# A change to a kernel

A Trainium2 kernel in Tile. Each change is traced through the code before it is run; then its result is given, and at the end why.

## The inputs

From the reference program:

~~~python
kernel_name = 'mk_seq_postln_d1_jaxref_r4_360aa1'
_drawn_inputs = setup_inputs
def setup_inputs(seed: int=0):
    np.random.seed(seed)
    _w = jnp.asarray
    def _L0_attn_setup():
        import math
        import jax, jax.numpy as jnp
        import numpy as np
        EPS_SUM = 1e-07
        EPS_NORM = 1e-12
        def _l2norm(x, axis):
            n = jnp.sqrt(jnp.sum(x * x, axis=axis, keepdims=True))
            return x / jnp.maximum(n, EPS_NORM)
        key = jax.random.key(seed)
        ks = jax.random.split(key, 5)
        b, N, C = (4, 1024, 256)
        x = jax.random.normal(ks[0], (b, N, C), dtype=jnp.float32)
        Wqkv = jax.random.normal(ks[1], (C, 3 * C), dtype=jnp.float32) / math.sqrt(C)
        bqkv = jax.random.normal(ks[2], (3 * C,), dtype=jnp.float32) * 0.01
        Wln = jax.random.normal(ks[3], (C, C), dtype=jnp.float32) / math.sqrt(C)
        bln = jax.random.normal(ks[4], (C,), dtype=jnp.float32) * 0.01
        return {'x': x, 'Wqkv': Wqkv, 'bqkv': bqkv, 'Wln': Wln, 'bln': bln}
    _L0_attn_in = _L0_attn_setup()
    def _L0_ffn_setup():
        import jax, jax.numpy as jnp
        import numpy as np
        B, S, D = (4, 1024, 256)
        E, H = (16, 128)
        key = jax.random.key(seed)
        k0, k1, k2, k3 = jax.random.split(key, 4)
        std = 1.0 / np.sqrt(D)
        input_tensor = jax.random.normal(k0, (B, S, D), dtype=jnp.float32)
        expert_sel = jax.random.normal(k1, (E, D), dtype=jnp.float32) * std
        keys = jax.random.normal(k2, (E, D, H), dtype=jnp.float32) * std
        values = jax.random.normal(k3, (E, H, D), dtype=jnp.float32) * (1.0 / np.sqrt(E * H))
        return {'input_tensor': input_tensor, 'expert_sel': expert_sel, 'keys': keys, 'values': values}
    _L0_ffn_in = _L0_ffn_setup()
    _d = {'L0_attn_x': _L0_attn_in['x'], 'L0_attn_Wqkv': _L0_attn_in['Wqkv'], 'L0_attn_bqkv': _L0_attn_in['bqkv'], 'L0_attn_Wln': _L0_attn_in['Wln'], 'L0_attn_bln': _L0_attn_in['bln'], 'L0_ffn_expert_sel': _L0_ffn_in['expert_sel'], 'L0_ffn_keys': _L0_ffn_in['keys'], 'L0_ffn_values': _L0_ffn_in['values']}
    _x0 = _d['L0_attn_x']
    _d['L0_attn_x'] = jax.random.normal(jax.random.fold_in(jax.random.key(seed), 1), (8, 1024, 256), dtype=_x0.dtype)
    del _x0
    return _d
def setup_inputs(seed=0):
    import zlib
    import numpy as np
    out = dict(_drawn_inputs(seed))
    spreads = {}
    factors = {'L0_attn_bln': 8.0}
    for name, (base, spread) in spreads.items():
        noise = np.random.default_rng([zlib.crc32(name.encode()), seed]).standard_normal(out[name].shape)
        drawn = base * np.exp(spread * noise) if base else spread * noise
        out[name] = jnp.asarray(drawn.astype(out[name].dtype))
    for name, factor in factors.items():
        out[name] = (out[name] * factor).astype(out[name].dtype)
    return out
~~~

## The kernel

This version passes the check below. Lines that stand in the diff are not repeated here, as marked.

~~~python
import math
from contextlib import ExitStack
import concourse.bass as bass
import concourse.tile as tile
from concourse import bass_isa, mybir
from concourse._compat import with_exitstack
F32 = mybir.dt.float32
FR = mybir.dt.float32r
AF = mybir.ActivationFunctionType
ALU = mybir.AluOpType
AX = mybir.AxisListType
ADD = bass_isa.ReduceOp.add
P = 128
D = 256
CH = 512
NE = 16
EPS_SUM = 1e-7
EPS_LN = 1e-5
LAG = 2
def f(ap):
    return ap.bitcast(F32)
@with_exitstack
def attn_ffn_kernel(ctx, tc, x, xT, wqkv, wvT, wln, bcols, bqkv, selT, keys, values, outT):
    nc = tc.nc
    NTOK = x.shape[0]
    NCHK = NTOK // CH
    SEQ = 1024
    PER_B = SEQ // CH
    const = ctx.enter_context(tc.tile_pool(name="const", bufs=1))
    sb = ctx.enter_context(tc.tile_pool(name="sb", bufs=1))
    ps = ctx.enter_context(tc.tile_pool(name="ps", bufs=1, space=bass.MemoryType.PSUM))
    dram = ctx.enter_context(tc.tile_pool(name="dram", bufs=2, space=bass.MemoryType.DRAM))
    nc.scalar.preload_act_table_set("natural_log_exp_and_others")
    def cst(val, nm):
        t = const.tile([P, 1], F32, tag=nm, name=nm)
        nc.vector.memset(t, val)
        return t
    c_zero = cst(0.0, "c_zero")
    c_eps = cst(EPS_SUM, "c_eps")
    c_20ln2 = cst(20.0 * math.log(2.0), "c_20ln2")
# ... lines 41 to 98 stand in the diff
        m = sb.tile([P, 4], F32, tag="tiny", name="cm", bufs=8)
        nc.vector.tensor_reduce(m[:, :n], src, AX.X, ALU.add)
        nc.vector.tensor_scalar(m[:, :n], m[:, :n], -1.0 / D, None, ALU.mult)
        for k in range(n):
# ... lines 103 to 110 stand in the diff
    nc.vector.tensor_reduce(bm, brow[:, :, :D], AX.X, ALU.add)
# ... lines 112 to 176 stand in the diff
            for j in range(2):
                tt = 2 * g + j
                tk = slice(tt * P, (tt + 1) * P)
                i = 0
                for k in range(2):
# ... lines 182 to 189 stand in the diff
            )
            for j in range(2):
                tt = 2 * g + j
                nc.scalar.activation(
                    k2[:, tt, :], k2[:, tt, :], AF.Square, bias=c_zero, accum_out=s[:, tt : tt + 1]
                )
            sg = s[:, 2 * g : 2 * g + 2]
            nc.vector.tensor_scalar(sg, sg, EPS_SUM, None, ALU.add)
            nc.vector.reciprocal(sg, sg)
            for j in range(2):
                tt = 2 * g + j
                nc.vector.tensor_scalar(k2[:, tt, :], k2[:, tt, :], s[:, tt : tt + 1], None, ALU.mult)
            nc.scalar.copy(kh[:, 2 * g : 2 * g + 2, :], kk)
# ... lines 203 to 213 stand in the diff
            if first:
                nc.gpsimd.tensor_tensor(acc[:, i, :], src[:, 0, :], src[:, 1, :], ALU.add)
# ... lines 216 to 221 stand in the diff
            i = 0
            for tt in range(4):
                dcol = slice(dt * P, (dt + 1) * P)
                for w, r in passes3(nh[c][:, tt, dcol], nl[c][:, tt, dcol], kh[:, tt, :], kl[:, tt, :]):
                    mm(pa[:, dt * D : (dt + 1) * D], w, r, i == 0, i == 11)
                    i += 1
# ... lines 228 to 258 stand in the diff
        nc.vector.tensor_scalar(kn, cs[:, 2:4], 1e-24, None, ALU.max)
        nc.scalar.activation(ky, kn, AF.Ln, bias=c_zero, scale=2.0**40)
        nc.scalar.activation(ky, ky, AF.Exp, bias=c_20ln2, scale=-0.5)
        nc.vector.scalar_tensor_tensor(ka, kn, -0.5, ky, ALU.mult, ALU.mult)
        nc.vector.tensor_tensor(ka, ka, ky, ALU.mult)
        nc.vector.scalar_tensor_tensor(ky, ka, 1.5, ky, ALU.add, ALU.mult)
        nc.vector.tensor_scalar(ky, ky, 1.0 / math.sqrt(SEQ), None, ALU.mult)
        pm = att_ps()
        h = sb.tile([P, 2, D], FR, tag="mh", name=f"mh{b}", bufs=1)
        l = sb.tile([P, 2, D], FR, tag="ml", name=f"ml{b}", bufs=1)
        mt = tmp2(f"mt{b}")
        for ct in range(2):
            cols = slice(ct * P, (ct + 1) * P)
            o = slice(ct * D, (ct + 1) * D)
            i = 0
            for k in range(2):
                for w, r in passes3(ah[:, k, cols], al[:, k, cols], wvlh[:, k, :], wvll[:, k, :]):
                    mm(pm[:, o], w, r, i == 0, i == 5)
                    i += 1
        for ct in range(2):
            o = slice(ct * D, (ct + 1) * D)
            nc.vector.scalar_tensor_tensor(
                mt[:, o], bvlbc, cs[:, ct : ct + 1], pm[:, o], ALU.mult, ALU.add
            )
            nc.vector.tensor_scalar(mt[:, o], mt[:, o], ky[:, ct : ct + 1], None, ALU.mult)
        mv = mt.rearrange("p (k c) -> p k c", k=2)
        nc.scalar.copy(h, mv)
# ... lines 286 to 297 stand in the diff
            ops = []
            for k in range(2):
                ops += passes3(wyh[:, k, cols], wyl[:, k, cols], xh[c][:, k, :], xl[c][:, k, :])
            for k in range(2):
# ... lines 302 to 377 stand in the diff
        mm(pb[:, :D], bvrep[:, k, :], wlc[:, k, :], k == 0, k == 1)
    bvlbc = const.tile([P, D], F32, tag="bvlbc", name="bvlbc")
    nc.vector.tensor_copy(bvlbc, pb[:, :D])
    for jt in range(2):
        for k in range(2):
            mm(
                pb[:, D + jt : D + jt + 1], wlc[:, k, jt * P : (jt + 1) * P],
                bc[:, 4 + k : 5 + k], k == 0, k == 1,
            )
    by = const.tile([P, 2], F32, tag="by", name="by")
    bls = const.tile([P, 1], F32, tag="bls", name="bls")
    blt = const.tile([P, 1], F32, tag="blt", name="blt")
    nc.vector.tensor_tensor(bls, bc[:, 6:7], bc[:, 7:8], ALU.add)
# ... lines 391 to 404 stand in the diff
    vwl = const.tile([P, NE, D], FR, tag="vwl", name="vwl")
    def load_expert_weights(g):
        es = slice(4 * g, 4 * g + 4)
        t = sb.tile([P, 4, 2, P], F32, tag="ld4", name=f"kst{g}", bufs=2)
        nc.sync.dma_start(out=t, in_=keys[es].rearrange("e (k p) h -> p e k h", p=P))
        nc.scalar.copy(kwh[:, es], t)
        nc.vector.tensor_tensor(kwl[:, es], t, f(kwh[:, es]), ALU.subtract)
        u = sb.tile([P, 4, D], F32, tag="ld4", name=f"vst{g}", bufs=2)
        nc.sync.dma_start(out=u, in_=values[es].rearrange("e h v -> h e v"))
# ... lines 414 to 425 stand in the diff
        sel = sb.tile([P, 1, CH], F32, tag="selb", name=f"selb{c}_{e}", bufs=4)
        nc.sync.dma_start(out=sel, in_=selt[c][e : e + 1, :].partition_broadcast(P))
        hp = ps.tile([P, CH], F32, tag="h", name=f"h{c}_{e}", bufs=3)
        i = 0
        for k in range(2):
            for w, r in passes3(kwh[:, e, k, :], kwl[:, e, k, :], ych[c][:, k, :], ycl[c][:, k, :]):
                mm(hp, w, r, i == 0, i == 5)
                i += 1
        nc.vector.scalar_tensor_tensor(hp, hp, 0.0, sel[:, 0, :], ALU.max, ALU.mult)
        a = sb.tile([P, CH], FR, tag="sh", name=f"sh{c}_{e}", bufs=2)
        b = sb.tile([P, CH], FR, tag="sl", name=f"sl{c}_{e}", bufs=2)
        nc.scalar.copy(a, hp)
        nc.vector.tensor_tensor(b, hp, f(a), ALU.subtract)
        sh[c, e], sl[c, e] = a, b
    def ffn2(c, e):
        if e == 0:
            wps[c] = [ps.tile([P, CH], F32, tag=f"w{v}", name=f"w{v}_{c}", bufs=1) for v in range(2)]
        a, b = sh.pop((c, e)), sl.pop((c, e))
        for v in range(2):
            cols = slice(v * P, (v + 1) * P)
            for i, (w, r) in enumerate(passes3(vwh[:, e, cols], vwl[:, e, cols], a, b)):
# ... lines 447 to 480 stand in the diff
        if i < len(work):
            c, e = work[i]
            if e == 0:
                if units is not None:
                    for _ in units:
                        pass
                units = att_units(c)
            ffn1(c, e)
            next(units, None)
        if i >= LAG:
            c2, e2 = work[i - LAG]
            ffn2(c2, e2)
            if e2 == NE - 1:
                finish(c2)
def kernel(**inputs):
    import numpy as np
    import concourse.bacc as bacc
    from concourse.bass_utils import run_bass_kernel_spmd
    g = {k[3:]: np.asarray(v) for k, v in inputs.items()}
    x = g["attn_x"]
    B, N, C = x.shape
    arrays = {
        "x": np.ascontiguousarray(x.reshape(B * N, C)),
        "xT": np.ascontiguousarray(x.reshape(B * N, C).T),
        "wqkv": np.ascontiguousarray(g["attn_Wqkv"]),
        "wvT": np.ascontiguousarray(g["attn_Wqkv"][:, 2 * C :].T),
        "wln": np.ascontiguousarray(g["attn_Wln"]),
        "bcols": np.ascontiguousarray(
            np.concatenate([g["attn_bqkv"], g["attn_bln"]]).reshape(8, P).T
        ),
        "bqkv": np.ascontiguousarray(g["attn_bqkv"]),
        "selT": np.ascontiguousarray(g["ffn_expert_sel"].T),
        "keys": np.ascontiguousarray(g["ffn_keys"]),
        "values": np.ascontiguousarray(g["ffn_values"]),
    }
    nc = bacc.Bacc("TRN2", target_bir_lowering=False, num_devices=1)
    args = [nc.dram_tensor(k, a.shape, mybir.dt.from_np(a.dtype), kind="ExternalInput").ap() for k, a in arrays.items()]
    o = nc.dram_tensor("outT", (C, B * N), F32, kind="ExternalOutput").ap()
    with tile.TileContext(nc, schedule_with_timeline_sim=True) as tc:
        attn_ffn_kernel(tc, *args, o)
    r = run_bass_kernel_spmd(nc, [arrays], core_ids=[0])
    return np.ascontiguousarray(r.results[0]["outT"].T).reshape(B, N, C)
~~~

## The check

Each version is built for the chip and then run in the instruction-level simulator with its race detector on. The run must end, and the outputs must be finite and agree with the reference within bounds. A version can fail by a data race, a semaphore race, a deadlock, NaN or inf, wrong values, a read of memory that it has not written, or a refusal by the build. The simulator fills memory that was never written with NaN and refuses most reads of bytes that still belong to an earlier tile. Tile gives a tile its slot at its first write; tiles of one tag take their slots in the order in which the code first writes them, while other ready work may be reordered; a deadlock over slots is found when the kernel is built.

## Change 1, to the kernel above

~~~diff
--- before.py
+++ after.py
@@ -41,58 +41,64 @@
     def att_ps():
         return ps.tile([P, CH], F32, tag="att", name="att", bufs=3)
     def tmp4(nm):
-        return sb.tile([P, 2, CH], F32, tag="t4", name=nm, bufs=4)
+        return sb.tile([P, 2, CH], F32, tag="t4", name=nm, bufs=6)
     def tmp2(nm):
-        return sb.tile([P, CH], F32, tag="t2", name=nm, bufs=4)
+        return sb.tile([P, CH], F32, tag="t2", name=nm, bufs=3)
     def mm(out, lhsT, rhs, start, stop):
         nc.tensor.matmul(out, lhsT, rhs, start=start, stop=stop)
     def passes3(ah, al, bh, bl):
         return [(ah, bh), (ah, bl), (al, bh)]
-    def colsum(sq, nm):
-        pre = tmp2(nm + "_pre")
-        nc.gpsimd.tensor_tensor(pre, sq[:, 0, :], sq[:, 1, :], ALU.add)
-        tot = tmp2(nm + "_tot")
-        nc.gpsimd.partition_all_reduce(tot, pre, P, ADD)
-        return tot
+    def colsum(sq, scr, fast):
+        if fast:
+            t = att_ps()
+            for k in range(2):
+                mm(t, ones, sq[:, k, :], k == 0, k == 1)
+            return t
+        nc.gpsimd.tensor_tensor(scr[:, 0, :], sq[:, 0, :], sq[:, 1, :], ALU.add)
+        nc.gpsimd.partition_all_reduce(scr[:, 1, :], scr[:, 0, :], P, ADD)
+        return scr[:, 1, :]
     def rsqrt_newton(v, y, n):
         a = tmp2("rs_a")
         nc.vector.scalar_tensor_tensor(a[:n], v, -0.5, y, ALU.mult, ALU.mult)
         nc.vector.tensor_tensor(a[:n], a[:n], y, ALU.mult)
         nc.vector.scalar_tensor_tensor(y, a[:n], 1.5, y, ALU.add, ALU.mult)
-    xh, xl, nh, nl = {}, {}, {}, {}
-    def load(c):
-        xf = sb.tile([P, 2, CH], F32, tag="ld4", name=f"xf{c}", bufs=2)
+    xf, xh, xl, nf, nh, nl = {}, {}, {}, {}, {}, {}
+    def fetch(c):
+        t = sb.tile([P, 2, CH], F32, tag="ld4", name=f"xf{c}", bufs=2)
         nc.sync.dma_start(
-            out=xf, in_=xT.rearrange("(k p) n -> p k n", p=P)[:, :, c * CH : (c + 1) * CH]
+            out=t, in_=xT.rearrange("(k p) n -> p k n", p=P)[:, :, c * CH : (c + 1) * CH]
         )
-        h = sb.tile([P, 2, CH], FR, tag="xh", name=f"xh{c}", bufs=3)
-        l = sb.tile([P, 2, CH], FR, tag="xl", name=f"xl{c}", bufs=3)
-        nc.scalar.copy(h, xf)
-        nc.gpsimd.tensor_tensor(l, xf, f(h), ALU.subtract)
+        xf[c] = t
+    def split_x(c, eng):
+        t = xf.pop(c)
+        h = sb.tile([P, 2, CH], FR, tag="xh", name=f"xh{c}", bufs=2)
+        l = sb.tile([P, 2, CH], FR, tag="xl", name=f"xl{c}", bufs=2)
+        nc.scalar.copy(h, t)
+        eng.tensor_tensor(l, t, f(h), ALU.subtract)
         xh[c], xl[c] = h, l
-    def load_nat(c):
-        xf = sb.tile([P, 4, D], F32, tag="ld4", name=f"nf{c}", bufs=2)
+    def fetch_nat(c):
+        t = sb.tile([P, 4, D], F32, tag="ld4", name=f"nf{c}", bufs=2)
         nc.sync.dma_start(
-            out=xf, in_=x[c * CH : (c + 1) * CH, :].rearrange("(t p) d -> p t d", p=P)
+            out=t, in_=x[c * CH : (c + 1) * CH, :].rearrange("(t p) d -> p t d", p=P)
         )
-        h = sb.tile([P, 4, D], FR, tag="nh", name=f"nh{c}", bufs=1)
-        l = sb.tile([P, 4, D], FR, tag="nl", name=f"nl{c}", bufs=1)
-        nc.scalar.copy(h, xf)
-        nc.gpsimd.tensor_tensor(l, xf, f(h), ALU.subtract)
+        nf[c] = t
+    def split_nat(c, eng, tags=("nh", "nl"), bufs=1):
+        t = nf.pop(c)
+        h = sb.tile([P, 4, D], FR, tag=tags[0], name=f"nh{c}", bufs=bufs)
+        l = sb.tile([P, 4, D], FR, tag=tags[1], name=f"nl{c}", bufs=bufs)
+        nc.scalar.copy(h, t)
+        eng.tensor_tensor(l, t, f(h), ALU.subtract)
         nh[c], nl[c] = h, l
-    load(0)
-    bc = const.tile([P, 8], F32, tag="bc", name="bc")
-    nc.sync.dma_start(out=bc, in_=bcols)
-    def stage(src):
-        t = sb.tile([P, 2, CH], F32, tag="ld4", name="stg", bufs=2)
+    def stage(src, nm):
+        t = tmp4(nm)
         v = t[:, :, :D]
         nc.sync.dma_start(out=v, in_=src)
         return v
-    def split(src, nm, shape, heng=None, leng=None):
+    def split(src, nm, shape):
         h = const.tile(shape, FR, tag=nm + "h", name=nm + "h")
         l = const.tile(shape, FR, tag=nm + "l", name=nm + "l")
         nc.scalar.copy(h, src)
-        (leng or nc.vector).tensor_tensor(l, src, f(h), ALU.subtract)
+        nc.vector.tensor_tensor(l, src, f(h), ALU.subtract)
         return h, l
     def center_rows(dst, src):
         n = src.shape[1]
@@ -103,8 +109,22 @@
             nc.vector.tensor_scalar(dst[:, k, :], src[:, k, :], m[:, k : k + 1], None, ALU.add)
     def wpart(i):
         return wqkv.rearrange("(k p) n -> p k n", p=P)[:, :, i * D : (i + 1) * D]
-    brow = sb.tile([P, 2, CH], F32, tag="ld4", name="brow", bufs=2)
+    sk_ = stage(wpart(1), "sk")
+    fetch(0)
+    brow = tmp4("brow")
     nc.sync.dma_start(out=brow[:, :, :D], in_=bqkv[: 2 * D].rearrange("(k n) -> k n", k=2).partition_broadcast(P))
+    bc = const.tile([P, 8], F32, tag="bc", name="bc")
+    nc.sync.dma_start(out=bc, in_=bcols)
+    sq_ = stage(wpart(0), "sq")
+    fetch_nat(0)
+    sl_ = stage(wln.rearrange("(k p) n -> p k n", p=P), "sl")
+    svT = stage(wvT.rearrange("(k p) n -> p k n", p=P), "svT")
+    fetch(1)
+    ones = const.tile([P, P], F32, tag="ones", name="ones")
+    nc.gpsimd.memset(ones, 1.0)
+    center_rows(sk_, sk_)
+    wkh, wkl = split(sk_, "wk", [P, 2, D])
+    split_x(0, nc.vector)
     bkbc = const.tile([P, 1, D], F32, tag="bkbc", name="bkbc")
     bq = const.tile([P, 2], F32, tag="bq", name="bq")
     bm = const.tile([P, 2], F32, tag="bm", name="bm")
@@ -112,65 +132,52 @@
     nc.vector.tensor_scalar(bm, bm, -1.0 / D, None, ALU.mult)
     nc.vector.tensor_scalar(bq, bc[:, 0:2], bm[:, 0:1], None, ALU.add)
     nc.vector.tensor_scalar(bkbc[:, 0, :], brow[:, 1, :D], bm[:, 1:2], None, ALU.add)
-    sq_ = stage(wpart(0))
-    center_rows(sq_, sq_)
-    wqh, wql = split(sq_, "wq", [P, 2, D])
-    sk_ = stage(wpart(1))
-    center_rows(sk_, sk_)
-    wkh, wkl = split(sk_, "wk", [P, 2, D])
     q2h, q2l = {}, {}
     ych, ycl, v1s = {}, {}, {}
     selt = {}
     accs, asb, mh, ml = {}, {}, {}, {}
-    def gen_q(c):
+    def gen_q(c, fast=False):
         pq = []
+        qs = tmp4(f"qs{c}")
+        scr = tmp4(f"qscr{c}")
         for ct in range(2):
             t = att_ps()
             cols = slice(ct * P, (ct + 1) * P)
-            i = 0
+            ops = []
             for k in range(2):
-                for w, r in passes3(wqh[:, k, cols], wql[:, k, cols], xh[c][:, k, :], xl[c][:, k, :]):
-                    mm(t, w, r, i == 0, i == 5)
-                    i += 1
-                    if i == 4 and ct == 0:
-                        yield
-            pq.append(t)
-            if ct == 0:
-                qs = tmp4("qs")
+                ops += passes3(wqh[:, k, cols], wql[:, k, cols], xh[c][:, k, :], xl[c][:, k, :])
+            for i, (w, r) in enumerate(ops):
+                mm(t, w, r, i == 0, i == 5)
             nc.scalar.activation(qs[:, ct, :], t, AF.Square, bias=bq[:, ct : ct + 1])
-            if ct == 0:
-                yield
-        tot = colsum(qs, "qt")
-        r = tmp2("qr")
+            yield
+        tot = colsum(qs, scr, fast)
+        r, e = scr[:, 0, :], scr[:, 1, :]
         nc.scalar.activation(r, tot, AF.Ln, bias=c_eps)
         nc.scalar.activation(r, r, AF.Exp, bias=c_zero, scale=-1.0)
-        nc.vector.scalar_tensor_tensor(tot, tot, EPS_SUM, r, ALU.add, ALU.mult)
-        nc.vector.scalar_tensor_tensor(r, tot, 2.0, r, ALU.subtract, ALU.mult, reverse0=True)
-        rb = r[:, None, :].to_broadcast([P, 2, CH])
-        nc.vector.tensor_tensor(qs, qs, rb, ALU.mult)
-        s2 = tmp4("s2")
-        nc.scalar.activation(s2, qs, AF.Square, bias=c_zero)
-        m = colsum(s2, "qn")
-        nc.vector.tensor_scalar(m, m, 1e-24, None, ALU.max)
-        y = tmp2("qy")
+        nc.vector.scalar_tensor_tensor(e, tot, EPS_SUM, r, ALU.add, ALU.mult)
+        nc.vector.scalar_tensor_tensor(r, e, 2.0, r, ALU.subtract, ALU.mult, reverse0=True)
+        nc.vector.tensor_tensor(qs, qs, scr[:, 0:1, :].to_broadcast([P, 2, CH]), ALU.mult)
+        nc.scalar.activation(scr, qs, AF.Square, bias=c_zero)
+        tot = colsum(scr, scr, fast)
+        m, y = scr[:, 1, :], scr[:, 0, :]
+        nc.vector.tensor_scalar(m, tot, 1e-24, None, ALU.max)
         nc.scalar.activation(y, m, AF.Ln, bias=c_zero, scale=2.0**40)
         nc.scalar.activation(y, y, AF.Exp, bias=c_20ln2, scale=-0.5)
         rsqrt_newton(m, y, P)
-        yb = y[:, None, :].to_broadcast([P, 2, CH])
-        nc.vector.tensor_tensor(qs, qs, yb, ALU.mult)
+        nc.vector.tensor_tensor(qs, qs, scr[:, 0:1, :].to_broadcast([P, 2, CH]), ALU.mult)
         h = sb.tile([P, 2, CH], FR, tag="q2h", name=f"q2h{c}", bufs=1)
         l = sb.tile([P, 2, CH], FR, tag="q2l", name=f"q2l{c}", bufs=1)
         nc.scalar.copy(h, qs)
-        nc.gpsimd.tensor_tensor(l, qs, f(h), ALU.subtract)
+        (nc.vector if fast else nc.gpsimd).tensor_tensor(l, qs, f(h), ALU.subtract)
         q2h[c], q2l[c] = h, l
-        yield
-    def gen_p(c):
+    k2s, k2h, k2l = {}, {}, {}
+    def gen_k(c, tags=("k2h", "k2l"), bufs=1):
         b = c // PER_B
         first = c % PER_B == 0
-        load_nat(c)
-        k2 = sb.tile([P, 4, D], F32, tag="t4", name=f"k2_{c}", bufs=4)
-        kh = sb.tile([P, 4, D], FR, tag="k2h", name=f"k2h{c}", bufs=1)
-        kl = sb.tile([P, 4, D], FR, tag="k2l", name=f"k2l{c}", bufs=1)
+        k2 = sb.tile([P, 4, D], F32, tag="t4", name=f"k2_{c}", bufs=6)
+        kh = sb.tile([P, 4, D], FR, tag=tags[0], name=f"k2h{c}", bufs=bufs)
+        kl = sb.tile([P, 4, D], FR, tag=tags[1], name=f"k2l{c}", bufs=bufs)
+        k2h[c], k2l[c] = kh, kl
         s = sb.tile([P, 4], F32, tag="tiny", name=f"ks{c}", bufs=8)
         for g in range(2):
             t = att_ps()
@@ -182,8 +189,6 @@
                     for w, r in passes3(xh[c][:, k, tk], xl[c][:, k, tk], wkh[:, k, :], wkl[:, k, :]):
                         mm(t[:, j * D : (j + 1) * D], w, r, i == 0, i == 5)
                         i += 1
-                if j == 0:
-                    yield
             kk = k2[:, 2 * g : 2 * g + 2, :]
             nc.vector.tensor_tensor(
                 kk, t.rearrange("p (j d) -> p j d", j=2), bkbc.to_broadcast([P, 2, D]), ALU.add
@@ -203,11 +208,12 @@
             nc.vector.tensor_tensor(
                 kl[:, 2 * g : 2 * g + 2, :], kk, f(kh[:, 2 * g : 2 * g + 2, :]), ALU.subtract
             )
-            yield
+            if g == 0:
+                yield
         if first:
             accs[b] = sb.tile([P, 2, D], F32, tag="acc", name=f"acc{b}", bufs=1)
         acc = accs[b]
-        ksq = sb.tile([P, 4, D], F32, tag="t4", name=f"ksq{c}", bufs=4)
+        ksq = sb.tile([P, 4, D], F32, tag="t4", name=f"ksq{c}", bufs=6)
         nc.scalar.activation(ksq, k2, AF.Square, bias=c_zero)
         for i, src in enumerate((k2, ksq)):
             nc.gpsimd.tensor_tensor(src[:, 0:2, :], src[:, 0:2, :], src[:, 2:4, :], ALU.add)
@@ -216,6 +222,10 @@
             else:
                 nc.gpsimd.tensor_tensor(src[:, 0, :], src[:, 0, :], src[:, 1, :], ALU.add)
                 nc.gpsimd.tensor_tensor(acc[:, i, :], acc[:, i, :], src[:, 0, :], ALU.add)
+        yield
+    def gen_a(c):
+        b = c // PER_B
+        kh, kl = k2h.pop(c), k2l.pop(c)
         pa = att_ps()
         n = 0
         for dt in range(2):
@@ -228,31 +238,34 @@
                     n += 1
                     if n % 8 == 0 and n < 24:
                         yield
-        if first:
+        if c % PER_B == 0:
             a = sb.tile([P, CH], F32, tag="asb", name=f"asb{b}", bufs=1)
             nc.scalar.copy(a, pa)
             asb[b] = a
         else:
-            a = asb[b]
-            nc.vector.tensor_tensor(a, pa, a, ALU.add)
+            nc.vector.tensor_tensor(asb[b], pa, asb[b], ALU.add)
         yield
-        if not first:
-            yield from gen_m(b)
-    def gen_m(b):
+    def gen_m(b, fast=False):
         a = asb[b]
         ah = sb.tile([P, 2, D], FR, tag="k2h", name=f"ah{b}", bufs=1)
         al = sb.tile([P, 2, D], FR, tag="k2l", name=f"al{b}", bufs=1)
         av = a.rearrange("p (k c) -> p k c", k=2)
         nc.scalar.copy(ah, av)
         nc.vector.tensor_tensor(al, av, f(ah), ALU.subtract)
-        red = sb.tile([P, 2 * D], F32, tag="t2", name=f"red{b}", bufs=4)
-        nc.gpsimd.partition_all_reduce(red, accs[b].rearrange("p i c -> p (i c)"), P, ADD)
-        scr = dram.tile([1, 2 * D], F32, tag="scr", name=f"scr{b}")
-        nc.sync.dma_start(out=scr, in_=red[0:1, :])
         cs = sb.tile([P, 4], F32, tag="tiny", name=f"cs{b}", bufs=8)
-        nc.sync.dma_start(
-            out=cs, in_=scr.rearrange("o (i p) -> (o p) i", p=P), allow_slow_non_contiguous=True
-        )
+        if fast:
+            t = att_ps()
+            for i in range(4):
+                mm(t[:, i : i + 1], accs[b][:, i // 2, (i % 2) * P : (i % 2 + 1) * P], ones[:, 0:1], True, True)
+            nc.vector.tensor_copy(cs, t[:, 0:4])
+        else:
+            red = tmp2(f"red{b}")
+            nc.gpsimd.partition_all_reduce(red, accs[b].rearrange("p i c -> p (i c)"), P, ADD)
+            scr = dram.tile([1, 2 * D], F32, tag="scr", name=f"scr{b}")
+            nc.sync.dma_start(out=scr, in_=red[0:1, :])
+            nc.sync.dma_start(
+                out=cs, in_=scr.rearrange("o (i p) -> (o p) i", p=P), allow_slow_non_contiguous=True
+            )
         kn = sb.tile([P, 2], F32, tag="kn", name=f"kn{b}", bufs=2)
         ky = sb.tile([P, 2], F32, tag="ky", name=f"ky{b}", bufs=2)
         ka = sb.tile([P, 2], F32, tag="ka", name=f"ka{b}", bufs=2)
@@ -286,12 +299,11 @@
         nc.vector.tensor_tensor(l, mv, f(h), ALU.subtract)
         mh[b], ml[b] = h, l
         yield
-    def gen_y(c):
+    def gen_y(c, fast=False):
         b = c // PER_B
-        yf = tmp4(f"yf{c}")
         h = sb.tile([P, 2, CH], FR, tag="ych", name=f"ych{c}", bufs=2)
         l = sb.tile([P, 2, CH], FR, tag="ycl", name=f"ycl{c}", bufs=2)
-        s2 = tmp4(f"ys{c}")
+        scr = tmp4(f"yscr{c}")
         for jt in range(2):
             cols = slice(jt * P, (jt + 1) * P)
             t = att_ps()
@@ -302,76 +314,67 @@
                 ops += passes3(mh[b][:, k, cols], ml[b][:, k, cols], q2h[c][:, k, :], q2l[c][:, k, :])
             for i, (w, r) in enumerate(ops):
                 mm(t, w, r, i == 0, i == 11)
-                if i % 4 == 3 and i < 11:
+                if i == 5:
                     yield
-            nc.scalar.activation(yf[:, jt, :], t, AF.Identity, bias=by[:, jt : jt + 1])
-            nc.scalar.copy(h[:, jt, :], yf[:, jt, :])
-            nc.gpsimd.tensor_tensor(l[:, jt, :], yf[:, jt, :], f(h[:, jt, :]), ALU.subtract)
-            nc.scalar.activation(s2[:, jt, :], yf[:, jt, :], AF.Square, bias=c_zero)
+            bj = by[:, jt : jt + 1]
+            nc.scalar.activation(h[:, jt, :], t, AF.Identity, bias=bj)
+            nc.scalar.activation(scr[:, jt, :], t, AF.Square, bias=bj)
+            nc.vector.scalar_tensor_tensor(l[:, jt, :], t, bj, f(h[:, jt, :]), ALU.add, ALU.subtract)
             yield
         ych[c], ycl[c] = h, l
         v1 = sb.tile([P, CH], F32, tag="v1", name=f"v1_{c}", bufs=2)
-        pre = tmp2("y_pre")
-        nc.gpsimd.tensor_tensor(pre, s2[:, 0, :], s2[:, 1, :], ALU.add)
-        nc.gpsimd.partition_all_reduce(v1, pre, P, ADD)
-        nc.vector.tensor_scalar(v1, v1, 1.0 / D, EPS_LN, ALU.mult, ALU.add)
+        tot = colsum(scr, scr, fast)
+        nc.vector.tensor_scalar(v1, tot, 1.0 / D, EPS_LN, ALU.mult, ALU.add)
         v1s[c] = v1
+        n = NE
+        a, z = scr[:n, 0, :], scr[:n, 1, :]
+        nc.scalar.activation(a, v1[:n], AF.Ln, bias=c_zero[:n])
+        nc.scalar.activation(a, a, AF.Exp, bias=c_zero[:n], scale=-0.5)
+        rsqrt_newton(v1[:n], a, n)
         yield
-        n = NE
-        rs = tmp2("rs1")
-        nc.scalar.activation(rs[:n], v1[:n], AF.Ln, bias=c_zero[:n])
-        nc.scalar.activation(rs[:n], rs[:n], AF.Exp, bias=c_zero[:n], scale=-0.5)
-        rsqrt_newton(v1[:n], rs[:n], n)
         t = att_ps()
         ops = []
         for k in range(2):
             ops += [(ew[:, k, :], h[:, k, :]), (ew[:, k, :], l[:, k, :])]
         for i, (w, r) in enumerate(ops):
             mm(t, w, r, i == 0, i == 3)
-        z = tmp2("z")
-        nc.scalar.copy(z[:n], t[32 : 32 + n, :])
-        nc.vector.tensor_tensor(z[:n], t[:n, :], z[:n], ALU.add)
-        nc.vector.tensor_tensor(z[:n], z[:n], rs[:n], ALU.mult)
-        nc.scalar.activation(z[:n], z[:n], AF.Exp, bias=c_zero[:n], scale=-1.0)
-        nc.vector.tensor_scalar(z[:n], z[:n], 2.0**62, 1.0, ALU.min, ALU.add)
-        g = tmp2("g")
-        nc.scalar.activation(g[:n], z[:n], AF.Ln, bias=c_zero[:n])
-        nc.scalar.activation(g[:n], g[:n], AF.Exp, bias=c_zero[:n], scale=-1.0)
-        nc.vector.tensor_tensor(z[:n], z[:n], g[:n], ALU.mult)
-        nc.vector.scalar_tensor_tensor(g[:n], z[:n], 2.0, g[:n], ALU.subtract, ALU.mult, reverse0=True)
+        nc.scalar.copy(z, t[32 : 32 + n, :])
+        nc.vector.tensor_tensor(z, t[:n, :], z, ALU.add)
+        nc.vector.tensor_tensor(z, z, a, ALU.mult)
+        nc.scalar.activation(z, z, AF.Exp, bias=c_zero[:n], scale=-1.0)
+        nc.vector.tensor_scalar(z, z, 2.0**62, 1.0, ALU.min, ALU.add)
+        nc.scalar.activation(a, z, AF.Ln, bias=c_zero[:n])
+        nc.scalar.activation(a, a, AF.Exp, bias=c_zero[:n], scale=-1.0)
+        nc.vector.tensor_tensor(z, z, a, ALU.mult)
+        nc.vector.scalar_tensor_tensor(a, z, 2.0, a, ALU.subtract, ALU.mult, reverse0=True)
         sd = dram.tile([NE, CH], F32, tag="sel", name=f"sel{c}")
-        nc.sync.dma_start(out=sd, in_=g[:n])
+        nc.sync.dma_start(out=sd, in_=a)
         selt[c] = sd
         yield
     def run(*gens):
         for g in gens:
             for _ in g:
                 pass
-    run(gen_q(0))
-    sl_ = stage(wln.rearrange("(k p) n -> p k n", p=P))
-    wlc = sb.tile([P, 2, D], F32, tag="t4", name="wlc", bufs=4)
+    run(gen_k(0))
+    center_rows(sq_, sq_)
+    wqh, wql = split(sq_, "wq", [P, 2, D])
+    run(gen_q(0, True))
+    split_x(1, nc.vector)
+    fetch_nat(1)
+    run(gen_k(1, ("ych", "ycl"), 2))
+    split_nat(0, nc.gpsimd)
+    run(gen_a(0))
+    wlc = tmp4("wlc")[:, :, :D]
     center_rows(wlc, sl_)
-    svT = stage(wvT.rearrange("(k p) n -> p k n", p=P))
     pw = att_ps()
     for dt in range(2):
         for k in range(2):
             mm(pw[:, dt * D : (dt + 1) * D], svT[:, k, dt * P : (dt + 1) * P], wlc[:, k, :], k == 0, k == 1)
-    wvl = sb.tile([P, 2, D], F32, tag="t4", name="wvl", bufs=4)
+    wvl = sb.tile([P, 2, D], F32, tag="selb", name="wvl", bufs=4)
     nc.vector.tensor_copy(wvl, pw.rearrange("p (k d) -> p k d", k=2))
     wvlh, wvll = split(wvl, "wvl", [P, 2, D])
-    wy = sb.tile([P, 2, D], F32, tag="t4", name="wy", bufs=4)
-    nc.vector.tensor_scalar(wy, wvl, -1.0 / D, None, ALU.add)
-    one = sb.tile([P, P], F32, tag="t2", name="one", bufs=4)
-    nc.gpsimd.memset(one, 1.0)
-    nc.gpsimd.affine_select(
-        out=one, in_=one, pattern=[[-1, P]], compare_op=ALU.is_equal, fill=0.0, base=0, channel_multiplier=1
-    )
-    for k in range(2):
-        cols = slice(k * P, (k + 1) * P)
-        nc.vector.tensor_tensor(wy[:, k, cols], wy[:, k, cols], one, ALU.add)
-    wyh, wyl = split(wy, "wy", [P, 2, D])
     pb = att_ps()
-    bvrep = sb.tile([P, 2, P], F32, tag="t2", name="bvrep", bufs=4)
+    bvrep = sb.tile([P, 2, P], F32, tag="selb", name="bvrep", bufs=4)
     for k in range(2):
         nc.vector.tensor_copy(bvrep[:, k, :], bc[:, 4 + k : 5 + k].to_broadcast([P, P]))
     for k in range(2):
@@ -391,14 +394,24 @@
     nc.gpsimd.partition_all_reduce(blt, bls, P, ADD)
     nc.vector.tensor_scalar(blt, blt, -1.0 / D, None, ALU.mult)
     nc.vector.scalar_tensor_tensor(by, pb[:, D : D + 2], blt, bc[:, 6:8], ALU.add, ALU.add)
+    split_nat(1, nc.vector, ("ych", "ycl"), 2)
+    run(gen_a(1), gen_m(0, True))
+    wy = sb.tile([P, 2, D], F32, tag="selb", name="wy", bufs=4)
+    nc.vector.tensor_scalar(wy, wvl, -1.0 / D, None, ALU.add)
+    one = sb.tile([P, P], F32, tag="selb", name="one", bufs=4)
+    nc.gpsimd.affine_select(
+        out=one, in_=ones, pattern=[[-1, P]], compare_op=ALU.is_equal, fill=0.0, base=0, channel_multiplier=1
+    )
+    for k in range(2):
+        cols = slice(k * P, (k + 1) * P)
+        nc.vector.tensor_tensor(wy[:, k, cols], wy[:, k, cols], one, ALU.add)
+    wyh, wyl = split(wy, "wy", [P, 2, D])
     ef = const.tile([P, 2, NE], F32, tag="ef", name="ef")
     nc.sync.dma_start(out=ef, in_=selT.rearrange("(k p) e -> p k e", p=P))
     ew = const.tile([P, 2, P], FR, tag="ew", name="ew")
     nc.vector.memset(f(ew), 0.0)
     nc.scalar.copy(ew[:, :, 0:NE], ef)
     nc.vector.tensor_tensor(ew[:, :, 32 : 32 + NE], ef, f(ew[:, :, 0:NE]), ALU.subtract)
-    load(1)
-    run(gen_p(0), gen_p(1))
     kwh = const.tile([P, NE, 2, P], FR, tag="kwh", name="kwh")
     kwl = const.tile([P, NE, 2, P], FR, tag="kwl", name="kwl")
     vwh = const.tile([P, NE, D], FR, tag="vwh", name="vwh")
@@ -414,12 +427,16 @@
         center_rows(u, u)
         nc.scalar.copy(vwh[:, es], u)
         nc.vector.tensor_tensor(vwl[:, es], u, f(vwh[:, es]), ALU.subtract)
+    run(gen_y(0, True))
     load_expert_weights(0)
-    run(gen_y(0))
+    run(gen_q(1))
+    fetch(2)
+    split_x(2, nc.gpsimd)
+    fetch_nat(2)
     for g in range(1, 4):
         load_expert_weights(g)
-    load(2)
-    run(gen_q(1), gen_p(2))
+    split_nat(2, nc.gpsimd)
+    run(gen_k(2), gen_a(2))
     sh, sl = {}, {}
     wps = {}
     def ffn1(c, e):
@@ -447,34 +464,46 @@
                 mm(wps[c][v], w, r, e == 0 and i == 0, e == NE - 1 and i == 2)
     def finish(c):
         w = tmp4(f"w{c}")
-        s2 = tmp4(f"ws{c}")
+        scr = tmp4(f"ws{c}")
+        last = c == NCHK - 1
+        v1 = v1s.pop(c)
+        nc.vector.tensor_scalar(v1, v1, EPS_LN, None, ALU.mult)
         for v in range(2):
             nc.vector.tensor_tensor(w[:, v, :], wps[c][v], f(ych[c][:, v, :]), ALU.add)
         for v in range(2):
-            nc.gpsimd.tensor_tensor(w[:, v, :], w[:, v, :], f(ycl[c][:, v, :]), ALU.add)
-            nc.scalar.activation(s2[:, v, :], w[:, v, :], AF.Square, bias=c_zero)
-        tot = colsum(s2, "wt")
-        v1 = v1s.pop(c)
-        nc.vector.tensor_scalar(v1, v1, EPS_LN, None, ALU.mult)
-        nc.vector.scalar_tensor_tensor(tot, tot, 1.0 / D, v1, ALU.mult, ALU.add)
-        y = tmp2("wy")
-        nc.scalar.activation(y, tot, AF.Ln, bias=c_zero)
+            (nc.vector if last else nc.gpsimd).tensor_tensor(w[:, v, :], w[:, v, :], f(ycl[c][:, v, :]), ALU.add)
+            nc.scalar.activation(scr[:, v, :], w[:, v, :], AF.Square, bias=c_zero)
+        tot = colsum(scr, scr, last)
+        den, y = scr[:, 1, :], scr[:, 0, :]
+        nc.vector.scalar_tensor_tensor(den, tot, 1.0 / D, v1, ALU.mult, ALU.add)
+        nc.scalar.activation(y, den, AF.Ln, bias=c_zero)
         nc.scalar.activation(y, y, AF.Exp, bias=c_zero, scale=-0.5)
-        rsqrt_newton(tot, y, P)
-        yb = y[:, None, :].to_broadcast([P, 2, CH])
-        nc.vector.tensor_tensor(w, w, yb, ALU.mult)
+        rsqrt_newton(den, y, P)
+        nc.vector.tensor_tensor(w, w, scr[:, 0:1, :].to_broadcast([P, 2, CH]), ALU.mult)
         nc.sync.dma_start(
             out=outT.rearrange("(k p) n -> p k n", p=P)[:, :, c * CH : (c + 1) * CH], in_=w
         )
     def att_units(c):
+        if c + 3 < NCHK:
+            fetch(c + 3)
         if c + 1 < NCHK:
-            if c + 3 < NCHK:
-                load(c + 3)
-            yield from gen_y(c + 1)
+            yg = gen_y(c + 1)
+            for _ in range(4):
+                yield next(yg)
+        if c + 3 < NCHK:
+            split_x(c + 3, nc.gpsimd)
+            fetch_nat(c + 3)
         if c + 2 < NCHK:
             yield from gen_q(c + 2)
+        if c + 1 < NCHK:
+            next(yg)
+            yield from yg
         if c + 3 < NCHK:
-            yield from gen_p(c + 3)
+            split_nat(c + 3, nc.gpsimd)
+            yield from gen_k(c + 3)
+            yield from gen_a(c + 3)
+            if (c + 3) % PER_B == PER_B - 1:
+                yield from gen_m((c + 3) // PER_B)
     work = [(c, e) for c in range(NCHK) for e in range(NE)]
     units = None
     for i in range(len(work) + LAG):
~~~

### Trace

**1. Hunks, in order.**
- Helpers: tag `t4` goes from 4 to 6 bufs, `t2` from 4 to 3. `colsum` gains a fast matmul form into an `att` bank.
- `load` and `load_nat` are split into fetch and split parts. `xh`/`xl` go from 3 to 2.
- Prologue: staging moves to `t4`, new const `ones`, new DMA order.
- `gen_q`: temporaries folded into one `scr`.
- `gen_p` becomes `gen_k`, `gen_a` and `gen_m`. Chunk 1 borrows the `ych`/`ycl` slots.
- `gen_m(fast)`: column sums by matmul.
- `gen_y`: no `yf`, one `scr`, different yields.
- Weight setup: `wvl`, `bvrep`, `wy`, `one` move to `selb`.
- `finish` and `att_units`: reordered, with a fast last chunk.

**2. Space.** Per partition, `t4` adds 2 x 4 KiB, `t2` drops 2 KiB, `xh` and `xl` drop 4 KiB each, and `ones` adds 512 bytes. The net is a decrease of 1.5 KiB. PSUM stays at att 3 + h 3 + w 2 = 8 banks, since each fast sum uses `att_ps()`.

**3. `ld4`, two slots.** First writes run xf0, nf0, xf1, nf1, kst0, vst0, xf2, nf2, kst1 and onward. Can `fetch(1)`, written before `split_x(0, nc.vector)`, block? It waits for xf0. The split needs only xf0, already fetched, and no later DMA. nf1 takes the slot freed by `split_x(1)`. nf2 stays held while experts 1 to 3 load, but they can alternate on the other slot, and `split_nat(2)` depends on none of them. No cycle.

**4. `t4`, six slots.** Prologue: sk, brow, sq, sl, svT, k2_0. ksq0 needs a seventh: sk frees after `split(sk_...)`. qs0 and qscr0 can take brow's (read by the `bkbc` lines) and sq's (split before `gen_q(0, True)`). k2_1, ksq1 and wlc follow with only sl and svT held long. Steady state writes yscr, w, ws, qs, qscr, k2, ksq; w and ws free without needing any of the later ones.

**5. `xh`, two slots.** `gen_y(c)` still reads `xh[c]`, so each lives long. Prologue: xh0 and xh1; `gen_y(0, True)` precedes `split_x(2, ...)`. Unit 0: xh1 and xh2 are live, four `next(yg)` issue every matmul of `gen_y(1)`, then `split_x(3)` takes xh1's slot. Unit 12 ends with `split_x(15)`; units 13 to 15 skip it. Each reuse follows the last read.

**6. Single-slot tags.** `q2h`: in a unit, the four steps of `gen_y(c+1)` (one at `i == 5` and one at the end, for each jt) finish all reads before `gen_q(c+2)` writes. `k2h`: k2h0, read by `gen_a(0)`; ah0 in `gen_m(0)`; k2h2; k2h3; ah1. `mh`: mh1 is written at the end of unit 0, after `gen_y(1)` used mh0. `acc` and `asb` for batch 1 are first written after `gen_m(0, True)`. `nh` goes nh0, nh2, nh3, each after the preceding `gen_a`.

**7. Borrowed `ych`/`ycl`.** Order: kh1, nh1, ych0, ych1. ych0 needs kh1 read out by `gen_a(1)`, and ych1 needs a slot after that too; both reads come earlier. [P, 4, D] and [P, 2, CH] are both 4 KiB.

**8. Does the new yield place `ych[c+1]` ahead of `finish(c-1)`?** Take c = 1. At i = 16 the first step issues six matmuls of jt 0. At i = 17 the second step writes `h[:, 0, :]`, before `finish(0)` in the same iteration, while both slots belong to ych0 and ych1. Before the change that write came one step later, after `finish(0)`. So the write must wait for instructions that stand behind it in the code.

**9. Following that wait.** Does `finish(0)` need anything behind the blocked write? Its `w0` is in `t4`, after `yscr2`. `yscr2` is first written by `activation(scr[:, jt, :], t, AF.Square, bias=bj)`, which reads PSUM t and `by`, not h, so it is ready work. `finish(0)` then needs wps[0], completed by `ffn2(0, 15)`, whose inputs came from `ffn1(0, 15)`. Its `colsum` is the slow form, with no `att` bank, and its `rs_a` precedes any blocked `t2` tile. The held `att` bank of jt 0 delays nothing in `finish(0)`. wps[1] is first written at i = 18, after it. No cycle closes. The same holds for c = 15; `finish(15)` is fast, but no `gen_y` remains then.

**10. `colsum` aliasing.** Slow with sq = scr: row 0 becomes row 0 + row 1, elementwise in place, then the all-reduce fills row 1. In `gen_q`, `tot` is row 1 and `e` is row 1, r is row 0: `(tot + eps) * r` goes in place, then r = (2 - e) * r. Correct. Fast: tot is PSUM, e is first written by that line, r by Ln. In the second sum m = row 1 and y = row 0, with m written from tot before use. Tile orders these overlaps, the GpSimd pair included; the Trainium skill's GPSIMD Engine Reference demands a completion wait where a Pool instruction reads other cores' partitions.

**11. Fast matmul operands.** `ones` and the squares are both F32, [128,128] against [128,512], one bank. In `gen_m`, output i is the sum over p of acc[p, i//2, (i%2)*128 + m], placed at cs[m, i]; this equals the old "(i p)" rearrangement. Four `True, True` groups share a bank: the skill's PSUM page says start clears bits, not data, and none of the four adds later, so the columns survive. `nc.vector.tensor_copy(cs, t[:, 0:4])` covers all four.

**12. `gen_y` arithmetic.** h = rounded(t + bj), scr = (t + bj)^2, l = (t + bj) - f(h): one PSUM input each, the same values as through `yf`. v1 is taken from tot before `a` overwrites row 0. a is the inverse root after Newton, and z is row 1, filled by `nc.scalar.copy(z, t[32 : 32 + n, :])`. The next sigmoid lines reuse a only after `z * a`. `v1` is not altered by `rsqrt_newton`, which writes only its scratch and y.

**13. Names and order.** `wvlh` and `bvlbc` precede `gen_m(0, True)`; `by`, `wyh`, `ew` precede `gen_y(0, True)`; `kwh` precedes the loads. `selb` holds wvl, bvrep, wy, one: four, and wvl survives to `wy`. `one` is written in full by `affine_select` from `ones`. `next(yg)` in a unit is the fifth step, setting `ych` and `v1`; the sixth writes `selt[c+1]`. Leftover steps are drained at the next e == 0, before `ffn1(c+1, 0)`.

**14. Last chunk.** `finish(15)` reads v1, `w`, and tot in PSUM with v1 in SBUF: one PSUM input. `den` and y occupy rows 1 and 0 after the matmuls read them.

**15. Weighing.** No wrong index, stale tile or illegal operand was found. The riskiest access is the early first write of `ych[c+1]` ahead of `finish(c-1)`. It is closed by `tot = colsum(scr, scr, last)` with last false, together with the Square line that does not depend on h. The forecast is a pass; the residual doubt is a slot deadlock.

Verdict before the run: it passes the check (chance of passing: 82 in 100).

### Result

The version deadlocked.

~~~text
DeadlockException: Deadlock detected!
Tile ych2_1260 (needed by I-1296, InstActivation from kernel.py::320) is waiting for a slot of tag 'ych' of pool 'sb' (bufs=2); all of that tag's slots are held by ych0_441, ych1_713.
Tile sh1_2_1335 (needed by I-1337, InstTensorCopy from kernel.py::454) is waiting for a slot of tag 'sh' of pool 'sb' (bufs=2); all of that tag's slots are held by sh1_0_1254, sh1_1_1286.
Tile w0_1_1346 (needed by I-1348, InstMatmult from kernel.py::48) is waiting for a slot of tag 'w0' of pool 'ps' (bufs=1); all of that tag's slots are held by w0_0_767.
Tile w1_1_1347 (needed by I-1351, InstMatmult from kernel.py::48) is waiting for a slot of tag 'w1' of pool 'ps' (bufs=1); all of that tag's slots are held by w1_0_768.
Tile xh5_1934 (needed by I-1936, InstTensorCopy from kernel.py::76) is waiting for a slot of tag 'xh' of pool 'sb' (bufs=2); all of that tag's slots are held by xh3_818, xh4_1397.
Tile xf6_2374 (needed by I-2375, InstDMACopy from kernel.py::68) is waiting for a slot of tag 'ld4' of pool 'sb' (bufs=2); all of that tag's slots are held by nf5_1938, xf5_1795.
Tile h1_5_1421 (needed by I-1422, InstMatmult from kernel.py::48) is waiting for a slot of tag 'h' of pool 'ps' (bufs=3); all of that tag's slots are held by h1_2_1327, h1_3_1356, h1_4_1385.
Tile att_1433 (needed by I-1434, InstMatmult from kernel.py::48) is waiting for a slot of tag 'att' (without tag= or offset=, a tile's tag is its name) of pool 'ps' (bufs=3); all of that tag's slots are held by att_1263, att_1339, att_1405.
Tile selb1_9_1614 (needed by I-1615, InstDMACopy from kernel.py::444) is waiting for a slot of tag 'selb' of pool 'sb' (bufs=4); all of that tag's slots are held by selb1_5_1419, selb1_6_1447, selb1_7_1515, selb1_8_1565.
Tile nh5_2066 (needed by I-2068, InstTensorCopy from kernel.py::89) is waiting for a slot of tag 'nh' of pool 'sb' (bufs=1); all of that tag's slots are held by nh4_1529.
[cut]
~~~

## Trying a fix

ych2 waits at I-1296, the Identity write of h, while ych0 and ych1 hold both slots. ych0 is last read by finish(0), which comes after that write at i = 17. w0_1 and w1_1 also wait for finish(0) to read w0_0 and w1_0; without them sh1_0 and sh1_1 stay held. Those two holding both sh slots shows that ffn2(0, 15) was scheduled, so finish(0) had its sums and likely lacked only its t4 slot, behind yscr2. The message is cut before any t4 entry. Step 9 let the Square pass the waiting Identity; the run does not bear that out. The fault is the single yield at i == 5, which put the first ych write one step earlier. A repair can put it and yscr2 after finish(0). One empty first step in att_units does this for every chunk and leaves gen_y alone.

~~~diff
--- before.py
+++ after.py
@@ -488,4 +488,5 @@
             fetch(c + 3)
         if c + 1 < NCHK:
+            yield
             yg = gen_y(c + 1)
             for _ in range(4):
~~~

Now i = 16 is empty, i = 17 issues only six matmuls before finish(0), and ych2 and yscr2 are first written at i = 18. w0 and ws0 precede yscr2 in t4, so finish(0) needs no blocked activation. A unit has at most 14 yields against 16 iterations, and no memory is added. The risk is a t4 or att cycle hidden by this one, since the cut message leaves the t4 link inferred. Chance of passing: 83 in 100.

The patched version passed the check.

The pass bears out that the position of the unit's early writes against `finish` decides this deadlock; the patched version was not run on a chip. The patch moves the first writes of `ych2` and `yscr2` together, so the pass does not tell them apart. The t4 link stays inferred, since no run tested it alone. The patch cures the fault and keeps the split yields, but gives up one interleaving step per unit, in unit 0 without need. The added step is not quite empty: `fetch(c + 3)` stands before the new `yield`, so i = 16 still issues `fetch(4)`. Moving `next(units, None)` below `finish(c2)` would be another place.

## Why change 1 failed

The check's statement bears on the case: a tile gets its slot at its first write, in code order within a tag, and only other ready work may be reordered. Where no other slot of the tag can come free first, a last read that stands behind a blocked write is safe only if nothing on its way depends on that write or shares its order. The earlier yield at `i % 4 == 3 and i < 11` kept the first write in a unit's third step, after `finish`.

On a chip. The build stops while the instructions are being ordered, so no program exists and nothing reaches a chip.

The trace in hindsight. Step 8 found the place and the right wait: "the write must wait for instructions that stand behind it in the code". Step 9 then closed it wrongly with "No cycle closes". It assumed that the Square line, the `w0` tile and the vector adds of `finish(0)` would all be placed past the blocked write. The check's statement says only that ready work may be reordered. The patched version, which starts `gen_y` one step later and so puts both the `ych` write and the Square behind `finish`, passes.

Step 5 also misplaces `split_x(15)`: in unit 12 it comes after the four `next(yg)` steps, not at the unit's end. Nor do those four steps issue "every matmul of `gen_y(1)`": the matmuls with `ew` come in the sixth step, though they read h and l, not `xh`. Neither slip affects the result. Step 15 repeats the error of step 9 when it calls the early write of `ych[c+1]` closed.

To carry over. When a change moves yields in an interleaved generator, count the step at which each tile is first written and compare it with the code position of the last read of the slot it needs. A first write placed before that read should count as a likely deadlock, unless nothing on the way to the read shares a tag, depends on the blocked write or shares its order.
